# A change to a kernel

A Trainium2 kernel in Tile. Each change is traced through the code before it is run; then its result is given, and at the end why.

## The inputs

From the reference program:

~~~python
kernel_name = 'mk_gnn_resnorm_d1_gnn_r16_466f2a'
~~~

The reference program's inputs, by name, type and shape:

~~~text
x: float32 [3125, 128]
src: int32 [100000]
dst: int32 [100000]
edge_type_5: int32 [100000]
L0_gnn_W_Q: float32 [5, 8, 128, 16]
L0_gnn_W_K: float32 [5, 8, 128, 16]
L0_gnn_W_V: float32 [5, 8, 128, 16]
L0_gnn_attn_bias: float32 [5, 8]
L0_gnn_out_proj_w: float32 [128, 128]
L0_gnn_out_proj_b: float32 [128]
L0_gnn_ln_gamma: float32 [128]
L0_gnn_ln_beta: float32 [128]
~~~

## The kernel

This version passes the check below. Parts that the changes do not touch are left out, as marked.

~~~python
import math
from contextlib import ExitStack
import concourse.bass as bass
import concourse.tile as tile
from concourse import mybir
from concourse._compat import with_exitstack
from concourse.masks import make_identity
F32 = mybir.dt.float32
BF16 = mybir.dt.bfloat16
I32 = mybir.dt.int32
U8 = mybir.dt.uint8
AF = mybir.ActivationFunctionType
# ... lines 13 to 16 left out
P = 128
N = 3125
NT = 25
NP = NT * P
R = 5
HEADS = 8
HD = 16
H = 128
E = 100000
C = 782
# ... lines 27 to 37 left out
GE = 512
T = GE // P
NGR = -(-E // GE)
HG = 99
HR = NGR - HG
G3 = 3
LASTG = 2
STEPS = [(NGR - LASTG) % G3] + [G3] * ((NGR - LASTG) // G3) + [LASTG]
NST = len(STEPS)
G0 = [sum(STEPS[:k]) for k in range(NST + 1)]
AT = [(k, i) for k in range(NST) for i in range(STEPS[k])]
WN = 25
WR = WN * R
# ... lines 51 to 54 left out
L3 = G3 * LANES
SEG = 64
# ... lines 57 to 61 left out
PW = H + HEADS
# ... lines 63 to 74 left out
TB = T * G3 + 1
# ... lines 76 to 112 left out
def full_at(b):
    last = P * E // N * (b + 1) + slack(b + 1)
    return -(-min(E, last) // GE) - 1 if b < NT - 1 else NGR - 1
# ... lines 116 to 124 left out
):
# ... lines 126 to 135 left out
    const = ctx.enter_context(tc.tile_pool(name="const", bufs=1))
# ... lines 137 to 141 left out
    def keep(name, shape, dt=F32):
        return const.tile(shape, dt, name=name)
    idx = keep("idx", [P, T, NGR], I32)
    nkey = keep("nkey", [P, T, NGR])
    over = keep("over", [P, NGR, R])
    shut = keep("shut", [P, R, NT0], BF16)
    first = keep("first", [1, NGR], I32)
    window = keep("window", [1, NGR], I32)
    oT = keep("oT", [P, N + WN])
    out_wT = keep("out_wT", [P, H])
    gamma_t = keep("gamma_t", [P, H])
    beta_t = keep("beta_t", [P, H])
    floor = keep("floor", [L3, 1])
    lift = keep("lift", [1, H])
    wq = keep("wq", [P, R, H])
    wkv = keep("wkv", [P, R, 2, H])
    xg = keep("xg", [P, EARLY, H])
    nkx = keep("nkx", [P, EARLY])
    def kv_tile(name, n):
        pool = ctx.enter_context(tc.tile_pool(name=f"pool_{name}", bufs=1))
        return pool.tile([P, n * T * G3, KVW], F32, name=name)
# ... lines 163 to 171 left out
    def busy(n):
        for _ in range(n):
            nc.tensor.matmul(none, zero[:, :P], zero, start=True, stop=True)
    nc.scalar.preload_act_table_set("natural_log_exp_and_others")
    ident = keep("ident", [P, P])
    make_identity(nc, ident)
    full = (NT - 1) * P
    xn = keep("xn", [P, NT, H])
    nc.vector.memset(xn[:, NT - 1, :], 0.0)
    wn = load.tile([2 * R * HEADS, H * HD], F32, name="wn", tag="wn")
    at, step = T * G0[EARLY0 + 1] * P, T * G3 * P
# ... lines 183 to 199 left out
        nc.scalar.dma_start(
            xf,
            bass.AP(
                tensor=src.tensor, offset=src.offset + at, ap=[[1, P], [step, FIRST], [1, 1]]
            ),
        )
    early_src = load_early(nc.sync, "early_src", src)
    load_weights(nc.scalar, wn[: R * HEADS, :], w_k)
    load_weights(nc.sync, wn[R * HEADS :, :], w_v)
    load_x(0, 2, nc.scalar)
    load_x(2, 4)
    def load_rows(name, a, pad):
        t = load.tile([HG, 2, GE], I32, name=name)
        nc.vector.memset(t[:, 1, :], pad)
        nc.sync.dma_start(t[:, 0, :], a[: HG * GE].rearrange("(g i) -> g i", i=GE))
        nc.sync.dma_start(
            t[: HR - 1, 1, :], a[HG * GE : (NGR - 1) * GE].rearrange("(g i) -> g i", i=GE)
        )
        return t
    def last_row(t, a):
        rest = E - (NGR - 1) * GE
        nc.sync.dma_start(
            t[HR - 1 : HR, 1, :rest], a[(NGR - 1) * GE :].rearrange("(g i) -> g i", g=1)
        )
    mid = SEG + 1
    dst_w = load.tile([HG, 2, mid + GE + SEG], I32, name="dst_w")
    nc.vector.memset(dst_w[:, 1, :], FAR)
    nc.vector.memset(dst_w[:, 0, :mid], -1)
    def rows_of(first, n):
        return bass.AP(
            tensor=dst.tensor, offset=dst.offset + first * GE - mid, ap=[[GE, n], [1, mid + GE + SEG]]
        )
    nc.sync.dma_start(dst_w[1:HG, 0, :], rows_of(1, HG - 1))
    nc.sync.dma_start(dst_w[: HR - 1, 1, :], rows_of(HG, HR - 1))
    dst_r = dst_w[:, :, mid : mid + GE]
    load_x(4, 8)
    src_r = load_rows("src_r", src, 0)
    typ_r = load_rows("typ_r", edge_type, 0)
    early_typ = load_early(nc.sync, "early_typ", edge_type)
    lr = load.tile([1, 1], I32, name="lr")
    nc.sync.dma_start(
        dst_w[0:1, 0, mid:], dst[: GE + SEG].rearrange("(g i) -> g i", g=1)
    )
    rest = E - (NGR - 1) * GE
    nc.sync.dma_start(
        dst_w[HR - 1 : HR, 1, : mid + rest],
        dst[(NGR - 1) * GE - mid :].rearrange("(g i) -> g i", g=1),
    )
    last_row(src_r, src)
    last_row(typ_r, edge_type)
    nc.sync.dma_start(lr, dst[E - 1 : E].rearrange("(o g) -> o g", o=1))
    base = load.tile([HG, 2], I32, name="base")
    def iota(name, pattern, n, base=0, mult=0, dt=F32, pool=const):
        t = pool.tile([P, n], dt, name=name)
        nc.gpsimd.iota(
            t, pattern=pattern, base=base, channel_multiplier=mult,
            allow_small_or_imprecise_dtypes=True,
        )
        return t
    row_of = iota("row_of", [[0, 1]], 1, mult=1)
    wide_at = iota("wide_at", [[1, R * P]], R * P)
    row_at = wide_at[:, :P]
    five = iota("five", [[R, WN]], WN, mult=-1, pool=load)
    nrel = iota("nrel", [[-1, R]], R, pool=load)
    lane = iota("lane", [[LANES, G3], [HEADS, R], [1, HEADS]], L3, mult=-1, pool=load)
    eps_t = keep("eps_t", [P, 1])
    nc.vector.memset(eps_t, LN_EPS)
    newton_t = keep("newton_t", [P, 1])
    nc.vector.memset(newton_t, math.log(NEWTON))
    ones = keep("ones", [P, P])
    nc.vector.memset(ones, 1.0)
# ... lines 271 to 276 stand in the diff
        if i == 0:
            nc.vector.memset(lo, 0.0)
        for b in range(i, NT - 1, 4):
            a, e = (full_at(b + j) + 1 if b + j < NT - 1 else NGR for j in range(2))
            if a < e:
                nc.vector.memset(lo[:, a:e], float(P * (b + 1)))
    def highest(i):
        for b in range(i, NT, 4):
            mine = [g for g in range(NGR) if block_of(g) == b]
            if mine:
                nc.vector.memset(hi[:, mine[0] : mine[-1] + 1], float(P * (b + 1) - 1))
    def clear(i):
        n = -(-(N + WN) // 4)
        nc.vector.memset(oT[:, i * n : min((i + 1) * n, N + WN)], 0.0)
    def early_turned_up(name, t):
        f = load.tile([EARLY, P], F32, name=f"{name}_f")
        nc.vector.tensor_copy(f, t)
        es = pps.tile([P, EARLY], F32, name="es", tag="wp", bufs=2)
        nc.tensor.transpose(es, f, ident[:EARLY, :EARLY])
        return es
    def early_types():
        nc.vector.tensor_scalar(
            nkx, early_turned_up("early_typ", early_typ), -float(P), row_of,
            op0=ALU.mult, op1=ALU.subtract,
        )
    busy(4)
    nc.vector.tensor_copy(xi, early_turned_up("early_src", early_src))
    busy(6)
    early_due = list(range(EARLY))
    def early_gather(n, leave=None):
        for _ in range(n):
            if not early_due:
                return
            e = early_due.pop(0)
            behind(
                nc.gpsimd.indirect_dma_start(
                    out=xg[:, e, :], out_offset=None, in_=x[:, :],
                    in_offset=bass.IndirectOffsetOnAxis(
                        ap=(xf if e < FIRST else xi)[:, e : e + 1], axis=0
                    ),
                ),
                leave,
            )
    early_gather(LEAD)
    def turn(b):
        tp = pps.tile([P, P], F32, name="tp", tag="tr", bufs=2)
        nc.tensor.transpose(tp, xn[:, b, :], ident)
        xT = work.tile([P, P], F32, name="xT", bufs=6)
        (nc.vector.tensor_copy if b == 0 else nc.scalar.copy)(xT, tp)
        return xT
    kv_to = wkv.rearrange("h r s (k d) -> h s r k d", d=HD)
    q_to = wq.rearrange("h r (k d) -> h r k d", d=HD)
    for n, d0 in enumerate(range(0, HD, 4)):
        if n == 2:
            xT = {b: turn(b) for b in range(2)}
        wp = pps.tile([P, 4, 2, R, HEADS], F32, name="wp", tag="pr", bufs=4)
        for d in range(4):
            nc.tensor.transpose(
                wp[:, d].rearrange("h s r k -> h (s r k)"), wn[:, d0 + d :: HD],
                ident[: 2 * R * HEADS, : 2 * R * HEADS],
            )
        for s in range(2):
            (nc.scalar.copy if n % 2 else nc.vector.tensor_copy)(
                kv_to[:, s, :, :, d0 : d0 + 4], wp[:, :, s].rearrange("h d r k -> h r k d")
            )
    held = {}
    marks = []
    def load_query_weights():
        held["wnq"] = load.tile([R * HEADS, H * HD], F32, name="wnq", tag="wn")
        load_weights(nc.sync, held["wnq"], w_q)
    def query_weights(d0):
# ... lines 348 to 396 left out
    def weights_a():
        nc.sync.dma_start(beta_t, beta.partition_broadcast(P))
        nc.sync.dma_start(gamma_t, gamma.partition_broadcast(P))
        nc.sync.dma_start(ow, out_w)
    def weights_b():
        for i in range(G3):
# ... lines 403 to 407 left out
    def project_weights():
        nc.vector.tensor_scalar(floor, floor, -4.0, NEG4, op0=ALU.mult, op1=ALU.add)
        nc.vector.tensor_tensor(lift, lift, beta_t[0:1, :], op=ALU.subtract)
# ... lines 411 to 413 left out
    gather_heads = keep("gather_heads", [P, G3, HEADS])
# ... lines 415 to 582 left out
    live = {}
    def groups(k):
        return range(G0[k], G0[k + 1]) if 0 <= k < NST else ()
    def starts(table, a, b, engine):
        _, at = nc.values_load_multi_w_load_instructions(
            table[0:1, a:b],
            engines=[engine],
# ... lines 590 to 606 left out
            if n - b == P:
                b = n
            made = nc.vector.tensor_scalar(
                hot[:, a:b], kt[:, a:b], row_of, None, op0=ALU.is_equal
            )
            if b == n:
                break
        live["hot", k] = hot
        return made
    def fetch_rows(k):
        a, b = G0[k] + (k > 0), min(G0[k + 1] + 1, NGR)
        bytes_ = q_d.rearrange("n h -> (n h)").bitcast(U8)
        for g, f in zip(range(a, b), starts(window, a, b, SPE)):
            live["qw", g] = qw = ahead.tile([P, 3, H], BF16, name="qw", bufs=QWB)
            nc.sync.dma_start(
                qw.rearrange("p s h -> p (s h)").bitcast(U8),
                bytes_[bass.ds(f, P * WINB)].rearrange("(p h) -> p h", h=WINB),
            )
    made = {}
    def turned_q(b):
        tp = pps.tile([P, P], F32, name="tp", tag="tr", bufs=2)
        nc.tensor.transpose(tp, xn[:, b, :], ident)
        made["xt", b] = xt = work.tile([P, P], F32, name="xT", bufs=6)
        nc.scalar.copy(xt, tp)
        made["q3", b] = work.tile([P, R, 3, H], BF16, name="q3", tag="kvs", bufs=4)
    def product_q(b, c0, c1):
        n_ = c1 - c0
        pr = pps.tile([P, 4, H], F32, name="pr", tag="pr", bufs=4)
        nc.tensor.matmul(pr[:, :n_], made["xt", b], wq[:, c0:c1, :], start=True, stop=True)
        made["pr", b, c0] = pr[:, :n_]
        nc.scalar.copy(made["q3", b][:, c0:c1, 0, :], pr[:, :n_])
    def parts_q(b, c0, c1):
        pr, q3 = made["pr", b, c0], made["q3", b][:, c0:c1]
        nc.vector.tensor_tensor(pr, pr, q3[:, :, 0, :], op=ALU.subtract)
        nc.scalar.copy(q3[:, :, 1, :], pr)
        marks.append(
            nc.vector.tensor_tensor(q3[:, :, 2, :], pr, q3[:, :, 1, :], op=ALU.subtract)
        )
    for b in range(NT):
        if b + 2 < NT:
            xT[b + 2] = turn(b + 2)
        table(b, xT.pop(b))
        for f in side.get(b, ()):
            f()
    fetch_keys(1)
    halves = [(b, c0, c1) for b in range(first_q) for c0, c1 in ((0, RH), (RH, R))]
    turned_q(0)
    turned_q(1)
    query_weights(0)
    query_weights(8)
    for n, (b, c0, c1) in enumerate(halves):
        product_q(b, c0, c1)
        if c0 and b + 2 < first_q:
            turned_q(b + 2)
        for h in halves[max(n - 1, 0) : n] + (halves[-1:] if n == len(halves) - 1 else []):
            parts_q(*h)
            if h[1]:
                store_rows(h[0], made["q3", h[0]])
    along(keyr, 0, put_key)
    along(keyr, 1, put_key)
    begins()
    spills()
    types(1, range(R))()
    project_weights()
    wide_ends()
    sorted_ends()
    early_ends()
    late_ends()
    checks()
    pre.close()
    ps = ctx.enter_context(tc.tile_pool(name="ps", bufs=1, space=PSUM))
# ... lines 678 to 683 stand in the diff
        at = k % KVB
        return (early, at * T * G3) if at < KVA else (late, (at - KVA) * T * G3)
    def runs(a, b):
        out_ = []
        for q in range(a, b):
            k = AT[q // T][0]
            kv, at = place(k)
            at += q - T * G0[k]
            if out_ and out_[-1][0] is kv and out_[-1][2] == at:
                out_[-1][2] += 1
            else:
                out_.append([kv, at, at + 1])
        return out_
    early_at = {EARLY0 + e: e for e in range(EARLY)}
    assert max(early_at) < NST - 1
    tiles = [
        [
            q for q in range(T * G0[k], min(T * G0[k + 1], NTILE))
            if q > T * G0[k] or k - 1 not in early_at
        ]
        for k in range(NST)
    ]
    issued = []
    def gather(leave=None, n=1):
        for q in sum(tiles, [])[len(issued) :][: max(n, 0)]:
            ((kv, at, _),) = runs(q, q + 1)
            behind(
                nc.gpsimd.indirect_dma_start(
                    out=kv[:, at, :], out_offset=None, in_=kv_d[:, :],
                    in_offset=bass.IndirectOffsetOnAxis(
                        ap=idx[:, q % T, q // T : q // T + 1], axis=0
                    ),
                ),
                leave,
            )
            issued.append(q)
    def point(k, j, leave):
        at = k + (j + 1) / POINTS
        at += KV_LEAD - (KV_LEAD - KV_LOW) * min(max(at / (NST - 3), 0.0), 1.0)
        whole = min(int(at), NST)
        n = sum(len(t) for t in tiles[:whole])
        if whole < NST:
            n += int((at - whole) * len(tiles[whole]) + 1e-6)
        gather(leave, n - len(issued))
    def turn_q(b):
        tp = mid[:, 3 * P :]
        nc.tensor.transpose(tp, xn[:, b, :], ident)
        live["tp", b] = tp
    def turned(b):
        live["xT", b] = xT = flow.tile([P, P], F32, name="xTq", bufs=1)
        nc.scalar.copy(xT, live.pop(("tp", b)))
    def queries(b, c0, c1):
        if c0 == 0:
            live["q3", b] = flow.tile([P, R, 3, H], BF16, name="q3", bufs=2)
        pr = fin[:, : (c1 - c0) * H].rearrange("p (c h) -> p c h", h=H)
        nc.tensor.matmul(pr, live["xT", b], wq[:, c0:c1, :], start=True, stop=True)
        live["pr", b, c0] = pr, live["q3", b][:, c0:c1], c1 - c0
    def first_part(b, c0):
        pr, q3, n = live["pr", b, c0]
        nc.scalar.copy(q3[:, :, 0, :], pr)
    def remainder(b, c0):
        pr, q3, n = live.pop(("pr", b, c0))
        nc.vector.tensor_tensor(pr, pr, q3[:, :, 0, :], op=ALU.subtract)
        live["rem", b, c0] = pr, q3
    def second_part(b, c0):
        rem, q3 = live["rem", b, c0]
        nc.scalar.copy(q3[:, :, 1, :], rem)
    def third_part(b, c0):
        rem, q3 = live.pop(("rem", b, c0))
        nc.vector.tensor_tensor(q3[:, :, 2, :], rem, q3[:, :, 1, :], op=ALU.subtract)
    def store_q(b):
        live.pop(("xT", b))
        store_rows(b, live.pop(("q3", b)))
    def fetch_masks(k):
        n = len(groups(k))
        live["mk", k] = mk = flow.tile([L3, MW], BF16, name="mk", bufs=2)
# ... lines 760 to 764 left out
    def spread_q(k):
        hot = live.pop(("hot", k))
        n = B0[k + 1] - B0[k]
        dest = [qe[:, j, :] for j in range(min(n, T * G3))]
        if k == 0:
            live["qe0"] = qe0 = fin[:, :H]
# ... lines 771 to 783 left out
    def products(k, c0=0, c1=None):
# ... lines 785 to 792 left out
        for kv, c0, c1 in runs(a, b):
            m = n + c1 - c0
            made = nc.vector.tensor_tensor(
                kv[:, c0:c1, :H], kv[:, c0:c1, :H], qe[:, n:m], op=ALU.mult
# ... lines 797 to 799 left out
    def piece(k, g):
# ... lines 801 to 804 left out
        lg = qe[:, c0, : (b - a) * HEADS].rearrange("p (t k) -> p t k", k=HEADS)
# ... lines 806 to 813 left out
        if b - a < T:
            nc.vector.memset(lanes_of(k)[:SEG, (T - 1) * (G3 + 1) + n], 0.0)
        return made, summed
    def lanes_of(k):
        if ("lx", k) not in live:
            live["lx", k] = flow.tile([P, T * (G3 + 1), R, HEADS], F32, name="lx", bufs=2)
        return live["lx", k]
    spare = qe[:, 2 * T, : (T * G3 + 1) * HEADS].rearrange("p (t k) -> p t k", k=HEADS)
# ... lines 822 to 833 left out
    def logits(k):
# ... lines 835 to 838 left out
        if k == 0:
            l0 = spare[:, T * G3 :]
# ... lines 841 to 843 left out
            nc.vector.memset(lx[P - SEG :, (T - 2) * (G3 + 1)], 0.0)
# ... lines 845 to 853 left out
    def closed_lanes(k):
# ... lines 855 to 859 left out
        else:
            closed(into[:, 1:n], lg[:, : T * (n - 1)], a)
            closed(into[:, n : n + 1, : T - 1], lg[:, T * (n - 1) :], a + T * (n - 1))
            nc.vector.memset(lx[:SEG, (T - 1) * (G3 + 1) + n], 0.0)
    def pass_on(k):
        n = len(groups(k))
        if k + 1 < NST:
# ... lines 867 to 873 left out
    def turned_lanes(k, c, p, w, t, j):
        n = len(groups(k))
        j += (t + T - 1) % T * (G3 + 1)
# ... lines 877 to 883 left out
        at = live["lt", k][:n, SEG + WIDE :]
# ... lines 885 to 891 left out
    def early_places(k):
        e = early_at[k]
        live["diag"] = at = flow.tile([P, R * P], F32, name="diag", bufs=1)
        nc.scalar.activation(at, wide_at, AF.Abs, bias=nkx[:, e : e + 1], scale=1.0)
        nc.scalar.activation(at, at, AF.Relu, bias=1.0, scale=-1.0)
    def early_turn(k, lt):
        e, at = early_at[k], live.pop("diag")
        for c0, c1 in ((0, GE), (GE, R * P)):
            nc.tensor.matmul(lt[:, c0:c1], xg[:, e, :], at[:, c0:c1], start=True, stop=True)
        live["xr"] = flow.tile([P, R * P], F32, name="xr", bufs=1)
    def early_turned(lt):
        nc.scalar.copy(live["xr"], lt[:, : R * P])
    def early_rows(k):
        xr = live.pop("xr")
        live["rows"] = rows = mid[:, P : 3 * P]
# ... lines 907 to 911 left out
    def early_keep(k):
        ((kv, c0, _),) = runs(B0[k + 1] - 1, B0[k + 1])
        nc.scalar.copy(kv[:, c0, :], live.pop("rows"))
    def scans(k):
        n = len(groups(k)) * LANES
        mk, lt = live.pop(("mk", k)), live["lt", k][:n, SEG : SEG + WIDE]
        live["run", k] = run = flow.tile([L3, WIDE], F32, name="run", bufs=1)
# ... lines 919 to 927 left out
    def less_max(k):
        n = len(groups(k)) * LANES
        lt, run = live.pop(("lt", k)), live.pop(("run", k))
        live["ls", k] = ls = flow.tile([L3, GE], F32, name="ls", bufs=1)
# ... lines 932 to 939 left out
    def turn_exps(k):
        n = len(groups(k))
        ls = live.pop(("ls", k))
        ex = mid[:, : T * n * HEADS].rearrange("p (t k) -> p t k", k=HEADS)
# ... lines 944 to 950 left out
    def weights(k):
        n = T * len(groups(k))
        live["wv", k] = wv = flow.tile([P, T * G3, PW], F32, name="wv")
# ... lines 954 to 956 left out
        wv, ex = live["wv", k], live["ex", k]
        kv, at = place(k)
        return nc.vector.tensor_tensor(
            heads(wv[:, a:b, :H]), heads(kv[:, at + a : at + b, H:]),
            ex[:, a:b, :, None].to_broadcast([P, b - a, HEADS, HD]), op=ALU.mult,
        )
    def places(g):
        k, i = AT[g]
        if k == NST - 1:
            at = end_slot()[:, i * T * WR :][:, : T * WR].rearrange("p (t w) -> p t w", t=T)
        else:
            at = flow.tile([P, T, WR], F32, name="at", bufs=5)
        n = tiles_of(g)
        for t in range(n):
            nc.scalar.activation(
                at[:, t, :], row_at[:, :WR], AF.Abs, bias=nkey[:, t, g : g + 1], scale=1.0
            )
        live["at", g] = at
        return nc.scalar.activation(at[:, :n], at[:, :n], AF.Relu, bias=1.0, scale=-1.0)
    def sums(g):
        k, i = AT[g]
        pp = live.get(("total", k, i))
        if pp is None:
            pp = total(k)[:, i]
        at, wv = live.pop(("at", g)), live["wv", k]
        end = tiles_of(g) - 1
        for t in range(end + 1):
            if g and t == end:
                last, j = AT[g - 1]
                nc.tensor.matmul(
                    pp[:R], over[:, g, :],
                    live["wv", last][:, T * j + T - 1, :],
                    start=False, stop=False,
                )
            nc.tensor.matmul(
                pp[:WR], at[:, t, :], wv[:, T * i + t, :], start=(t == 0), stop=(t == end)
            )
        if i == 0:
            live.pop(("wv", k - 1), None)
    def both(k):
        if ("both", k) not in live:
            live["both", k] = ps.tile([P, G3 * (PW + HEADS + WN)], F32, name="both")
        return live["both", k]
    def total(k):
        return both(k)[:, : G3 * PW].rearrange("p (g c) -> p g c", g=G3)
    def norm(k):
        n, pp = len(groups(k)), total(k)
        tot = live["both", k][:, G3 * PW : G3 * (PW + HEADS)].rearrange("p (g c) -> p g c", g=G3)[:WR, :n]
        begun = nc.vector.tensor_scalar_add(tot, pp[:WR, :n, H:PW], 1e-12)
        den = flow.tile([WR, G3, HEADS], F32, name="den", bufs=1)[:, :n]
        nc.vector.reciprocal(den, tot)
        o5 = flow.tile([WR, G3, H], F32, name="o5", bufs=1)
        ended = nc.vector.tensor_tensor(
            o5[:, :n].rearrange("p g (k d) -> p g k d", d=HD),
            pp[:WR, :n, :H].rearrange("p g (k d) -> p g k d", d=HD),
            den[:, :, :, None].to_broadcast([WR, n, HEADS, HD]),
            op=ALU.mult,
        )
        live["o5", k] = o5
        live.pop(("both", k))
        return begun, ended
    def last_norm(pp, tot, i):
        n = pp.shape[1]
        if i == 0:
            live["den"] = flow.tile([WR, G3, HEADS], F32, name="den", bufs=1)
            live["o5", NST - 1] = flow.tile([WR, G3, H], F32, name="o5", bufs=1)
        den, o5 = live["den"][:, i : i + n], live["o5", NST - 1][:, i : i + n]
        nc.vector.tensor_scalar_add(tot, pp[:WR, :, H:PW], 1e-12)
        nc.vector.reciprocal(den, tot)
        nc.vector.tensor_tensor(
            o5.rearrange("p g (k d) -> p g k d", d=HD),
            pp[:WR, :, :H].rearrange("p g (k d) -> p g k d", d=HD),
# ... lines 1029 to 1034 stand in the diff
            nc.tensor.matmul(nodes, live["o5", NST - 1][:, j], rsum[:WR], start=True, stop=True)
        for j, f in enumerate(at, i):
            nc.scalar.copy(oT[:, bass.ds(f, WN)], room[:, (j - i) * WN : (j - i + 1) * WN])
    def relations(k, room):
        o5 = live.pop(("o5", k))
        live["nodes", k] = nodes = room[:, : G3 * WN].rearrange("p (g w) -> p g w", g=G3)
        for i, g in enumerate(groups(k)):
            nc.tensor.matmul(nodes[:, i], o5[:, i], rsum[:WR], start=True, stop=True)
    def by_node(k):
        for i, f in enumerate(starts(first, G0[k], G0[k + 1], ACTE)):
            nc.scalar.copy(oT[:, bass.ds(f, WN)], live["nodes", k][:, i])
    def end_slot():
        kv, at = place(NST - 4)
        return kv.rearrange("p n c -> p (n c)")[:, at * KVW : (at + T * G3) * KVW]
    ends = [end_slot()[:, (12 + i) * H :][:, :H] for i in range(2)]
    lift_t = end_slot()[:, 14 * H : 15 * H]
    def load_lift():
# ... lines 1052 to 1058 stand in the diff
        n = min(P, N - b * P)
        pj = mid[:, (3 if b == begun else 1) * P :][:, :H]
        end = b >= NT - len(ends)
        if end:
            pj = (mid if b == NT - 1 else fin)[:, 3 * P :][:, :H]
        nc.tensor.matmul(pj[:n], oT[:, b * P : b * P + n], out_wT, start=True, stop=end)
        if not end:
            nc.tensor.matmul(pj[:n], ones[0:1, :n], lift, start=False, stop=True)
        live["pj", b] = pj
    def pair():
        return flow.tile([P, 2, nc.vector.BN_AGGR_DIM], F32, name="mv", bufs=4)
    def moments(mv, h, n):
        stats = flow.tile([P, nc.vector.BN_STATS_DIM], F32, name="stats")
        nc.vector.bn_stats(stats[:n], h)
# ... lines 1073 to 1083 stand in the diff
        if b >= NT - len(ends):
            xb = ends[b - NT + len(ends)]
        h = flow.tile([P, H], F32, name="h", bufs=1)
        nc.vector.tensor_tensor(h[:n], live.pop(("pj", b))[:n], xb[:n], op=ALU.add)
        moments(live["mv", b][:, 0, :], h[:n], n)
        live["h", b] = h
    def roots(b, c0=0, c1=2, last=False):
        sd = flow.tile([P, 2], F32, name="sd")
        if last:
            nc.scalar.activation(
                sd[:, c0:c1], live["mv", b][:, c0:c1, 1], AF.Sqrt, bias=eps_t, scale=1.0
            )
            live["sd", b] = sd, c0, c1, True
            return
        nc.scalar.activation(
            sd[:, c0:c1], live["mv", b][:, c0:c1, 1], AF.Ln, bias=eps_t, scale=1.0
        )
        nc.scalar.activation(sd[:, c0:c1], sd[:, c0:c1], AF.Exp, bias=newton_t, scale=-0.5)
        live["sd", b] = sd, c0, c1, False
    def norms(b):
        sd, c0, c1, last = live.pop(("sd", b))
        mv = live["mv", b]
        near = flow.tile([P, 2], F32, name="near")[:, c0:c1]
        sd_ = sd[:, c0:c1]
        if last:
            nc.vector.reciprocal(sd_, sd_)
        else:
            nc.vector.scalar_tensor_tensor(
                near, mv[:, c0:c1, 1], LN_EPS, sd_, op0=ALU.add, op1=ALU.mult
            )
            nc.vector.scalar_tensor_tensor(near, near, -1.0, sd_, op0=ALU.mult, op1=ALU.mult)
            nc.vector.scalar_tensor_tensor(
                sd_, near, 3.0 * NEWTON**2, sd_, op0=ALU.add, op1=ALU.mult
            )
        if b < NT and c0 == 0:
            n = min(P, N - b * P)
            h = live.pop(("h", b))
            nc.vector.scalar_tensor_tensor(
                h[:n], h[:n], mv[:n, 0, 0:1], gamma_t[:n], op0=ALU.subtract, op1=ALU.mult
            )
            y = flow.tile([P, H], F32, name="y")
            nc.vector.scalar_tensor_tensor(
                y[:n], h[:n], sd[:n, 0:1], xn[:n, b, :], op0=ALU.mult, op1=ALU.add
            )
            if ("mv", b + 1) not in live:
                live["mv", b + 1] = pair()
                nc.vector.memset(live["mv", b + 1], 0.0)
            nxt = live["mv", b + 1]
            moments(nxt[:, 1, :], y[:n], n)
            live["y", b] = y
        if b and c1 == 2:
            n = min(P, N - (b - 1) * P)
            z = flow.tile([P, H], F32, name="z")
            nc.vector.tensor_scalar(
                z[:n], live.pop(("y", b - 1))[:n], mv[:n, 1, 0:1], sd[:n, 1:2],
                op0=ALU.subtract, op1=ALU.mult,
            )
            live["z", b - 1] = z
    def store_z(b):
        n = min(P, N - b * P)
        z = live.pop(("z", b))
        m = n // 16 * 16
        nc.sync.dma_start(out[b * P : b * P + m, :], z[:m, :])
        if m < n:
            nc.scalar.dma_start(out[b * P + m : b * P + n, :], z[m:n, :])
    done_at = {b: AT[full_at(b)][0] + 2 for b in range(NT)}
    for b in range(1, NT):
        done_at[b] = max(done_at[b], done_at[b - 1] + 2)
    begun = max(b for b in range(NT) if done_at[b] < NST)
    block_at = {k: b for b, k in done_at.items() if b < begun}
    q_from = {}
    for b in range(first_q, NT):
        q = T * min(g for g in range(NGR) if min(block_of(g) + 1, NT - 1) >= b)
        q_from[b] = max(k for k in range(NST) if B0[k] <= q) - 6
    for b in range(NT - 2, first_q - 1, -1):
        q_from[b] = min(q_from[b], q_from[b + 1] - 2)
    assert q_from[first_q] >= 0
# ... lines 1161 to 1173 left out
    def take(k):
        if k + 2 < NST:
            fetch_masks(k + 2)
        if k + 3 < NST:
# ... lines 1178 to 1184 left out
    for k in range(NST - 1):
        new, old = k >= 1, k >= 2
        q0, (q, c0, c1), (q1, d0, _) = q_at.get(k), half(k), half(k - 1)
        done, rooted = block_at.get(k), block_at.get(k - 1)
        place_g, sum_g = list(groups(k - 1)), list(groups(k - 1))
        def place_next():
            return places(place_g.pop(0)) if place_g else None
        def sum_next():
            if sum_g:
                sums(sum_g.pop(0))
        soon, near = k + 2 in early_at, k + 1 in early_at
        if q1 is not None:
            second_part(q1, d0)
        if near:
            early_turned(lt)
        live["lt", k] = ps.tile([P, T * GE // 2], F32, name="lt")
        backward_masks(k)
        place_next()
        if near:
            early_rows(k + 1)
        if soon:
            early_places(k + 2)
        if k < NST - 2:
            point(k - 1, 6, products(k))
            point(k - 1, 7, weighted)
            point(k - 1, 8, logits(k))
            closed_lanes(k)
        else:
            places(G0[k])
            for g in range(G3 - 1):
                piece(k, g)
            made, summed = piece(k, G3 - 1)
            point(k - 1, 6, made)
            point(k - 1, 7, weighted)
            point(k - 1, 8, summed)
        turn_logits(k)
        kept = None
        if q1 is not None:
            third_part(q1, d0)
            if d0:
                store_q(q1)
        if old:
            for j, leave in enumerate(norm(k - 2)):
                point(k - 1, 9 + j, leave)
            relations(k - 2, fin[:, 3 * P :])
            by_node(k - 2)
        if k + 1 < NST:
            kept = spread_q(k + 1)
        point(k, 0, weigh(k - 1) if new else kept)
        point(k, 1, kept)
        pass_on(k)
        place_next()
        if near:
            early_keep(k + 1)
        sum_next()
        if q is not None:
            queries(q, c0, c1)
            first_part(q, c0)
        for j, leave in enumerate(scans(k)):
            point(k, 2 + j, leave)
        if k == done_at[begun]:
            project(begun)
        if done is not None:
            project(done)
        sum_next()
        lt = live["lt", k]
        less_max(k)
        exps(k)
        if q0 is not None:
            turn_q(q0)
            turned(q0)
        placed = place_next()
        if k + 2 < NST:
            point(k, 4, spot(k + 2))
        point(k, 5, placed)
        if done is not None:
            shifted(done)
            residual(done)
# ... lines 1263 to 1269 stand in the diff
            norms(rooted)
        if done is not None:
            roots(done)
        weighted = weights(k)
        take(k)
        if k == NST - 2:
            load_lift()
        if rooted:
            store_z(rooted - 1)
    k = NST - 1
    rest = [begun, begun + 1, begun + 2]
    g = list(groups(k))
    assert rest[-1] == NT - 1 and done_at[begun - 1] < k - 1 and done_at[begun] < k
    assert full_at(rest[1]) < G0[k] and len(g) == LASTG and len(issued) == NTILE - EARLY
    assert k not in early_at and not {k, k - 1} & set(block_at)
# ... lines 1285 to 1326 stand in the diff
            mybir.EngineType.SP, mybir.EngineType.Activation, mybir.EngineType.DVE,
            mybir.EngineType.PE, mybir.EngineType.Pool,
        ],
    )
    f = starts(first, G0[k], G0[k + 1], ACTE)
    n = LASTG - 1
    last_norm(
        total(k)[:, :n],
# ... lines 1335 to 1351 stand in the diff
    norms(NT)
    store_z(rest[2])
    ctx.close()
@with_exitstack
def general_path(
    ctx: ExitStack,
    tc: tile.TileContext,
    x: bass.AP,
    src: bass.AP,
    dst: bass.AP,
    edge_type: bass.AP,
    w_q: bass.AP,
    w_k: bass.AP,
    w_v: bass.AP,
    attn_bias: bass.AP,
    out_w: bass.AP,
    out_b: bass.AP,
    gamma: bass.AP,
    beta: bass.AP,
    out: bass.AP,
):
    nc = tc.nc
    const = ctx.enter_context(tc.tile_pool(name="const", bufs=1))
    dram = ctx.enter_context(tc.tile_pool(name="dram", bufs=1, space=DRAM))
    ps = ctx.enter_context(tc.tile_pool(name="ps", bufs=1, space=PSUM))
    q_tab = dram.tile([NROW + 1, QW], F32, name="q_tab")
    kv_tab = dram.tile([NROW + 1, KVW], F32, name="kv_tab")
    presorted = dram.tile([EP, 2], I32, name="presorted")
    by_pair = dram.tile([EP, 2], I32, name="by_pair")
    states = dram.tile([EP + 1, SW], F32, name="states")
    edges = ctx.enter_context(tc.tile_pool(name="edges", bufs=1))
    pay = edges.tile([P, C, 2], I32, name="pay")
    pos = edges.tile([P, C], F32, name="pos")
    pos_i = edges.tile([P, C], I32, name="pos_i")
    ones_c = edges.tile([P, C], F32, name="ones_c")
    nc.vector.memset(ones_c, 1.0)
    load_ctx = ExitStack()
    load = load_ctx.enter_context(tc.tile_pool(name="load", bufs=1))
    def load_edges(name, a, pad):
        t = load.tile([P, C], I32, name=name)
        nc.vector.memset(t, pad)
        for p0, p1 in ((0, 112), (112, 127)):
            rows = a[p0 * C : p1 * C]
            nc.sync.dma_start(t[p0:p1, :], rows.rearrange("(p c) -> p c", c=C))
        rest = E - 127 * C
        nc.sync.dma_start(t[127:128, :rest], a[127 * C : E].rearrange("(p c) -> p c", p=1))
        return t
    dst_t = load_edges("dst_t", dst, 0)
    typ_t = load_edges("typ_t", edge_type, R)
    src_t = load_edges("src_t", src, 0)
    x_t = const.tile([P, NT, H], F32, name="x_t")
    nc.vector.memset(x_t[:, NT - 1, :], 0.0)
    full = (NT - 1) * P
    nc.scalar.dma_start(x_t[:, : NT - 1, :], x[:full].rearrange("(i p) h -> p i h", p=P))
    nc.scalar.dma_start(x_t[: N - full, NT - 1, :], x[full:])
    ident = const.tile([P, P], F32, name="ident")
    make_identity(nc, ident)
    step_i = const.tile([P, P], I32, name="step_i")
    nc.gpsimd.iota(step_i, pattern=[[1, P]], base=0, channel_multiplier=-1)
    lane = const.tile([P, P], BF16, name="lane")
    nc.gpsimd.iota(
        lane, pattern=[[1, P]], base=0, channel_multiplier=0, allow_small_or_imprecise_dtypes=True
    )
    row0 = const.tile([P, 1], F32, name="row0")
    nc.gpsimd.iota(
        row0,
        pattern=[[0, 1]],
        base=-1,
        channel_multiplier=C,
        allow_small_or_imprecise_dtypes=True,
    )
    before = const.tile([P, P], F32, name="before")
    nc.vector.tensor_scalar(before, step_i, 0.0, None, op0=ALU.is_gt)
# ... lines 1425 to 1455 left out
    def rank_by_digit(n_values):
# ... lines 1457 to 1459 left out
        with tc.For_i(0, n_values, 1):
            nc.vector.tensor_scalar(here, digit, value, None, op0=ALU.is_equal)
            nc.vector.tensor_tensor_scan(run, ones_c, here, 0.0, op0=ALU.mult, op1=ALU.add)
            both = ps.tile([P, 2], F32, name="small", tag="small", bufs=2)
            nc.tensor.matmul(both[:, 0:1], before, run[:, C - 1 : C], start=True, stop=True)
            nc.tensor.matmul(both[:, 1:2], ones, run[:, C - 1 : C], start=True, stop=True)
            nc.vector.tensor_tensor(off, so_far, both[:, 0:1], op=ALU.add)
            nc.vector.scalar_tensor_tensor(run, run, off, here, op0=ALU.add, op1=ALU.mult)
            nc.vector.tensor_tensor(pos, pos, run, op=ALU.add)
            nc.vector.tensor_tensor(so_far, so_far, both[:, 1:2], op=ALU.add)
# ... lines 1470 to 1481 left out
    beta_t = const.tile([P, H], F32, name="beta_t")
    nc.sync.dma_start(beta_t, beta.partition_broadcast(P))
# ... lines 1484 to 1492 left out
    with tc.tile_pool(name="proj", bufs=2) as proj:
# ... lines 1494 to 1530 left out
    with tc.tile_pool(name="hist", bufs=2) as hist:
# ... lines 1532 to 1565 left out
        last = hist.tile([P, P], F32, name="last", bufs=1)
        nc.vector.tensor_tensor(last, first[:, :P], ends[:, 0, :], op=ALU.add)
        nc.vector.scalar_tensor_tensor(last, n_edges, 0.0, last, op0=ALU.is_gt, op1=ALU.mult)
        nc.vector.tensor_scalar_add(last_i, last, float(EP))
# ... lines 1570 to 1577 left out
    with tc.tile_pool(name="flow", bufs=2) as flow:
        old = None
        for g in range(NG):
            j0 = g * J
            q = flow.tile([P, J, QW], F32, name="q")
            kv = flow.tile([P, J, KVW], F32, name="kv")
# ... lines 1584 to 1593 left out
            st = flow.tile([P, J, SW], F32, name="st")
# ... lines 1595 to 1598 left out
            lg = flow.tile([P, J, HEADS], F32, name="lg")
# ... lines 1600 to 1613 left out
            ex = flow.tile([P, 2, J, HEADS], F32, name="ex")
# ... lines 1615 to 1651 left out
    with tc.tile_pool(name="carry", bufs=1) as carry:
# ... lines 1653 to 1656 left out
        same = carry.tile([P, P], F32, name="same")
# ... lines 1658 to 1712 left out
        add = carry.tile([P, H + HEADS], F32, name="add")
# ... lines 1714 to 1730 left out
    with tc.tile_pool(name="node", bufs=3) as node:
        def normed(y, h):
            stats = node.tile([P, nc.vector.BN_STATS_DIM], F32, name="stats")
            nc.vector.bn_stats(stats, h)
            mv = node.tile([P, nc.vector.BN_AGGR_DIM], F32, name="mv")
            nc.vector.bn_aggr(mv, stats)
            sd = node.tile([P, 1], F32, name="sd")
            nc.scalar.activation(sd, mv[:, 1:2], AF.Sqrt, bias=eps_t, scale=1.0)
            nc.vector.reciprocal(sd, sd)
            nc.vector.tensor_scalar(y, h, mv[:, 0:1], sd, op0=ALU.subtract, op1=ALU.mult)
        for i in range(NT):
# ... lines 1742 to 1773 left out
            nc.vector.tensor_tensor(y, y, beta_t, op=ALU.add)
# ... lines 1775 to 1810 left out
~~~

## The check

Each version is built for the chip and then run in the instruction-level simulator with its race detector on. The run must end, and the outputs must be finite and agree with the reference within bounds. A version can fail by a data race, a semaphore race, a deadlock, NaN or inf, wrong values, a read of memory that it has not written, or a refusal by the build. The simulator fills memory that was never written with NaN and refuses most reads of bytes that still belong to an earlier tile. Tile gives a tile its slot at its first write; tiles of one tag take their slots in the order in which the code first writes them, while other ready work may be reordered; a deadlock over slots is found when the kernel is built.

## Change 1, to the kernel above

~~~diff
--- before.py
+++ after.py
@@ -271,6 +271,8 @@
     vio = keep("vio", [P, 8])
     nc.vector.memset(vio, 0.0)
     rsum = keep("rsum", [P, WN])
+    still = keep("still", [P, 2 * P], BF16)
+    nc.vector.memset(still, 0.0)
     lo = load.tile([1, NGR], F32, name="lo")
     hi = load.tile([1, NGR], F32, name="hi")
     def lowest(i):
@@ -678,6 +680,7 @@
     late = kv_tile("kv_late", KVB - KVA)
     mid = ps.tile([P, 4 * P], F32, name="mid")
     qe = ps.tile([P, T * G3, H], F32, name="qe")
+    room = qe.rearrange("p n h -> p (n h)")
     fin = ps.tile([P, 4 * P], F32, name="fin")
     flow = ctx.enter_context(tc.tile_pool(name="flow", bufs=2))
     def place(k):
@@ -1029,6 +1032,9 @@
             den[:, :, :, None].to_broadcast([WR, n, HEADS, HD]),
             op=ALU.mult,
         )
+    def stir(n):
+        for _ in range(n):
+            nc.tensor.matmul(mid[:, P : 3 * P], still[:, :P], still, start=True, stop=True)
     def last_nodes(room, i, at):
         for j, f in enumerate(at, i):
             nodes = room[:, (j - i) * WN : (j - i + 1) * WN]
@@ -1052,7 +1058,7 @@
         nc.sync.dma_start(lift_t, out_b.partition_broadcast(P))
     def lifted(b):
         n = min(P, N - b * P)
-        nc.vector.tensor_tensor(
+        nc.gpsimd.tensor_tensor(
             ends[b - NT + len(ends)][:n], xn[:n, b, :], lift_t[:n], op=ALU.add
         )
     def project(b):
@@ -1073,11 +1079,12 @@
         nc.vector.bn_aggr(mv[:n], stats[:n])
     def shifted(b):
         n = min(P, N - b * P)
+        engine = nc.gpsimd if b >= begun else nc.vector
         if ("mv", b) not in live:
             live["mv", b] = pair()
-            nc.vector.memset(live["mv", b], 0.0)
+            engine.memset(live["mv", b], 0.0)
         xb = xn[:, b, :]
-        nc.vector.tensor_tensor(xb[:n], xb[:n], beta_t[:n], op=ALU.add)
+        engine.tensor_tensor(xb[:n], xb[:n], beta_t[:n], op=ALU.add)
     def residual(b):
         n = min(P, N - b * P)
         xb = xn[:, b, :]
@@ -1263,7 +1270,10 @@
         turn_exps(k)
         if soon:
             early_turn(k + 2, lt)
-        sum_next()
+        if k < NST - 2:
+            sum_next()
+        else:
+            stir(2)
         if q is not None:
             remainder(q, c0)
         if rooted is not None:
@@ -1285,42 +1295,44 @@
     assert not {k, k - 1, k - 2, k - 3} & set(q_at)
     ahead_g = list(groups(k - 1))
     live["lt", k] = lt = ps.tile([P, T * GE // 2], F32, name="lt")
+    bank = 2 * P * T
+    live["both", k - 1] = room[:, bank : bank + G3 * (PW + HEADS)]
+    shifted(begun)
+    for b in rest[1:]:
+        lifted(b)
+        shifted(b)
     for i in range(LASTG):
         piece(k, i)
     turn_logits(k)
     weigh(k - 1)
-    norm(k - 2)
-    relations(k - 2, fin[:, 3 * P :])
-    sums(ahead_g[0])
+    sum_next()
     places(ahead_g[1])
     places(ahead_g[2])
     places(g[0])
-    sums(ahead_g[1])
-    by_node(k - 2)
+    sums(ahead_g[0])
     scans(k)
     less_max(k)
+    sums(ahead_g[1])
     exps(k)
-    shifted(begun)
+    norm(k - 2)
     residual(begun)
-    for b in rest[1:]:
-        lifted(b)
-        shifted(b)
-    roots(begun, last=True)
     turn_exps(k)
+    relations(k - 2, fin[:, 3 * P :])
+    places(g[1])
     weights(k)
-    sums(ahead_g[2])
-    places(g[1])
-    room = qe.rearrange("p n h -> p (n h)")
     live["both", k] = room[:, : G3 * (PW + HEADS + WN)]
     live["total", k, LASTG - 1] = lt[:, :PW]
     for i in range(LASTG):
         weigh(k, i, i + 1)
+    roots(begun, last=True)
+    by_node(k - 2)
+    sums(ahead_g[2])
+    norm(k - 1)
+    norms(begun)
+    store_z(begun - 1)
     sums(g[0])
-    norm(k - 1)
     relations(k - 1, fin[:, 3 * P :])
     by_node(k - 1)
-    norms(begun)
-    store_z(begun - 1)
     tc.mark_branch_hint_location(
         "general", "LikelyTaken",
         engines=[
@@ -1335,17 +1347,17 @@
         room[:, G3 * PW : G3 * PW + n * HEADS].rearrange("p (g c) -> p g c", g=n)[:WR], 0,
     )
     sums(g[1])
+    project(rest[1])
     last_norm(lt[:, None, :PW], lt[:WR, None, PW : PW + HEADS], n)
-    project(rest[1])
     last_nodes(mid[:, P:], 0, f[:n])
     last_nodes(lt[:, GE:], n, f[n:])
     residual(rest[1])
     roots(rest[1], last=True)
     project(rest[2])
+    residual(rest[2])
     norms(rest[1])
+    roots(rest[2], last=True)
     store_z(begun)
-    residual(rest[2])
-    roots(rest[2], last=True)
     norms(rest[2])
     store_z(rest[1])
     roots(NT, 1, 2, last=True)
~~~

### Trace

1. The diff, in order.
 - `still` [128, 256] BF16 in `const`, 512 bytes a partition, with a memset.
 - `room` becomes an early view of `qe`.
 - New `stir(n)` writes `mid[:, P:3P]`.
 - `lifted` moves to GpSimd, and `shifted` does for `b >= begun`.
 - The third `sum_next()` of iteration NST-2 becomes `stir(2)`.
 - The tail sets `live["both", k - 1]` to columns 1024..1455 of `room`, moves `shifted`/`lifted` first, and reorders sums, norm, relations, by_node, roots, norms and store_z.
 - In the last hunk `project(rest[1])` precedes `last_norm`, and `residual(rest[2])` precedes `norms(rest[1])`.

2. Numbers. NGR = 196, STEPS = [2] + 64 × [3] + [2], NST = 66. In the tail k = 65, k-1 = 64, k-2 = 63. PSUM: `mid` 1 bank, `qe` 12·128 = 1536 fp32 = 3, `fin` 1, `lt` 1024 fp32 = 2, `both` 507 fp32 = 1, total 8. No new PSUM tile is added.

3. `stir` operands: `still[:, :P]` and `still` are BF16 in SBUF, zeroed by `nc.vector.memset(still, 0.0)`. The output is 256 fp32 within one bank, which is legal for TensorE. Does it destroy live data in `mid`? Columns 128..383 hold early rows and ordinary `pj`. At k = 64 `near` needs 65 in `early_at`, which `assert max(early_at) < NST - 1` forbids. `not {k, k-1} & set(block_at)` excludes an ordinary block at 64, and the residual of an earlier block was emitted in its own iteration. The `pj` of begun sits at column 384, outside the write.

4. `stir` uses start=True in the bank of `project(begun)`, whose second matmul accumulates. The Trainium skill's PSUM page says that a starting matmul clears the bits of the whole bank and leaves data alone. Both matmuls of `project(begun)` are emitted before `stir`, and MATMULs complete in program order, so the sum is finished. The exps from `turn_exps(k)` in columns 0..95 are complete data too; bits cleared afterwards do not harm a read. The PE write beside a reader of `mid` is one tensor, tracked by bank.

5. The deferred sum. At k = 64 `sum_g` is the three groups of step 63; two are popped in the iteration and the tail `sum_next()` pops the third through the same closure. Its `at` was placed by the third `place_next()`. Its `over` row reads `live["wv", 63]`, popped only by `sums(ahead_g[0])`, which follows. `live["both", 63]` is popped by `norm(k - 2)`, also later. Nothing is missing.

6. Slots of `at`, bufs=5. The order is a0, b0 (from `places(G0[k])` at k = 64), a1, a2, then b1, b2. The sixth, b2, takes the slot of a0, whose sum is in iteration 64. Step 65 uses `end_slot()` instead. For `wv`, bufs=2: `weights(65)` needs the slot of wv 63, whose last reader is `sums(ahead_g[0])`, emitted earlier. No circle arises.

7. The new home of total(64): columns 1024..1455 lie in the third bank of `qe`; 3·(136+8) = 432 fits within 512. Does step 65 use that bank? Step 65 has two groups and covers seven tiles of `qe`, columns below 896. `spare` starts at column 1024 (`qe[:, 2 * T, ...]`), but its printed use is in `logits`, called only for k < 64; lines 822 to 833 and part of `piece` are left out. All pieces and `turn_logits` are emitted before the first `sums(ahead_g[0])`, so a use there would precede on the same tracked tensor.

8. Accumulation there: each of the three groups begins with start at t == 0, adds `over`, and ends before the next begins. No other matmul goes to that bank between them; step 65 totals are in bank 0 (`room[:, :507]`) and in `lt`. `norm(k - 1)` follows `sums(ahead_g[2])` and reads 408 sums plus `tot` at 1024+408..1024+432, written by its own add first.

9. `wv` order for g[0]: `sums(g[0])` needs wv 64 for `over` and pops it; `sums(ahead_g[2])` is before. `o5` and `den` have bufs=1: `relations(k - 2)` reads o5 before `norm(k - 1)` writes the next, and `relations(k - 1)` precedes `last_norm`. `fin[:, 3P:]` holds nodes of 63 until `by_node(k - 2)`, then nodes of 64, then `pj` of rest[1]. `oT` windows are still copied in group order.

10. GpSimd: `ends`, `xn`, `lift_t`, `beta_t` and `mv` are SBUF. `lifted(b)` reads `xn` before `shifted(b)` adds beta, as before. Per-partition work stays on one Q7 core's partitions. `load_lift` is emitted at k = 64, so `lift_t` is written first, and a tracked wait covers the DMA. mv of 23 and 24 are cleared before `norms(begun)` writes the second half of mv 23. With `mv` bufs=4, the tiles 22, 23, 24, 25 fit.

11. The tightest spot: `h` has bufs=1, and `residual(rest[2])` now writes h 24 before `norms(rest[1])` reads h 23. Does that close a circle? h 24 waits for release of h 23, whose last reader is the `y` operation of `norms(23)`. That needs sd 23, `gamma_t`, `xn` and a `y` slot, all available. It does not need h 24. The other shared tag is `stats`: its code order is residual 24, then norms 23. But the stats of norms 23 come after its `y` operation, so the order can run: y 23, h 24, stats 24, stats 23. The ready operations of `norms(23)` may be taken ahead on VectorE while h 24 lacks a slot. `moments` of the two write different halves of mv 24. No circle follows from the printed lines, though it depends on that reordering.

12. Statistics order: `roots(rest[2])` reads both halves of mv 24, and `norms(rest[1])` and `residual(rest[2])` both precede it. `roots(rest[1])` follows `norms(begun)`. `roots(begun)` follows `residual(begun)`. Each sd then has its inputs.

13. `project(rest[1])` before `last_norm` touches `fin`, `oT` and the constant `out_wT` only; it already preceded `last_nodes`. `project(rest[2])` writes mid[:, 3P:] after `residual(begun)` consumed it, and follows `last_nodes`.

14. Weighing: the riskiest change is the single `h` slot, closed by the independence of `norms(23)` up to `y`; a build deadlock is the residual danger. The next is total(64) in `qe`, closed by column ranges. The forecast is that it passes.

Verdict before the run: it passes the check (chance of passing: 73 in 100).

### Result

The version deadlocked.

~~~text
DeadlockException: Deadlock detected!
Tile h_13916 (needed by I-13917, InstTensorTensor from kernel.py::1094) is waiting for a slot of tag 'h' (without tag= or offset=, a tile's tag is its name) of pool 'flow' (bufs=1); all of that tag's slots are held by h_13908.
If the tiles on a line above must be live at the same time, raise bufs= for their tag or give some of them another tag.
  line 1819, in kernel: with tile.TileContext(nc) as tc:
~~~

## Trying a fix

The message says that the tile h_13916, first written by I-13917, the `tensor_tensor` of `residual`, waits for the only slot of tag `h`, held by h_13908. Counting tiles and instructions back through `project(rest[2])`, `roots(rest[1], last=True)` and `moments` places h_13908 in `residual(rest[1])`, block 23, and h_13916 in block 24. The last reader of the former is the `y` operation in `norms(rest[1])`. The change moved `residual(rest[2])` ahead of that call, so two `h` tiles are live at once; the run-ahead of `norms(23)` on which step 11 relied did not free the slot. To keep the new order, the repair must give block 24 its own storage. Blocks 23 and 24 already own `ends` views that nothing printed reads after `residual`; writing the sum there keeps the new order and adds no SBUF.

~~~diff
--- before.py
+++ after.py
@@ -1091,5 +1091,5 @@
         if b >= NT - len(ends):
             xb = ends[b - NT + len(ends)]
-        h = flow.tile([P, H], F32, name="h", bufs=1)
+        h = xb if b >= NT - len(ends) else flow.tile([P, H], F32, name="h", bufs=1)
         nc.vector.tensor_tensor(h[:n], live.pop(("pj", b))[:n], xb[:n], op=ALU.add)
         moments(live["mv", b][:, 0, :], h[:n], n)
~~~

Blocks 23 and 24 no longer ask for tag `h`; only block 22 does in the tail, after block 21 has finished. The add runs in place, element by element, on separate 128-column views, columns 1536 to 1791 of `end_slot()`, clear of the 1000 columns of the last `at` tiles. Tags `stats`, `sd` and `y` keep two slots with their readers in order. The remaining risk is a second fault in the reordered tail, such as total(64) in `qe` against left-out lines. Chance of passing: 80 in 100.

The patched version passed the check.

The pass confirms that `h` was short of a slot in the last two blocks; why the scheduler did not run `norms(23)` ahead stays unexplained. The patch cures the fault for the check, keeps every moved call and adds no wait between the two blocks. The forecast's "after block 21 has finished" is true of its `h` alone: `norms(begun)` still makes its `z`. The patched version was not run on a chip.

## Why change 1 failed

The rule that decides is that a tile's slot must be free at its first write, so tiles of one tag live at the same time need as many `bufs`. The first half is stated under "The check", and the message reports the missing slot. That ready work may be reordered does not promise that a later reader is taken ahead to free the slot. Before the change, `norms(rest[1])` stood above `residual(rest[2])`, and one slot was enough.

On a chip. The build stops while the instructions are being ordered, so no program exists and nothing reaches a chip.

The trace in hindsight. Step 11 found the exact place and closed it wrongly: "The ready operations of `norms(23)` may be taken ahead on VectorE while h 24 lacks a slot." It took a permission to reorder for a guarantee, and itself admitted that the pass "depends on that reordering". The count of one slot against two live tiles could be read from the printed lines.

Step 14 repeated the false closure, though it named a build deadlock as the residual danger.

Step 7 left `spare` in the third `qe` bank to tracking; the run of the patched version shows no failure there.

To carry over. When a change moves the first write of a tile above the last read of an earlier tile of the same tag, count the tiles live in code order against `bufs`, and do not rely on the scheduler to pull the release ahead of the blocked write.
